# A change to a kernel

A Trainium2 kernel in raw Bass. Each change is traced through the code before it is run; then its result is given, and at the end why.

## The kernel

This version passes the check below. Parts that the changes do not touch are left out, as marked.

~~~python
import concourse.bass as bass
from concourse import mybir
from contextlib import ExitStack
fp32 = mybir.dt.float32
bf16 = mybir.dt.bfloat16
i32 = mybir.dt.int32
ALU = mybir.AluOpType
ACT = mybir.ActivationFunctionType
AX = mybir.AxisListType
P = 128
D = 64
H = 4
C = H * D
K = 8
UT = 2
BU = 6
PRE = 3
BC = 7
# ... lines 19 to 23 left out
PARTS = 3
EARLY = 2
RW = C + D + 2
NR_BUF = 4
# ... lines 28 to 36 left out
class Sizes:
    def __init__(self, nodes, edges):
        self.N, self.E = nodes, edges
        self.NB = -(-nodes // (P * BC)) * BC
        self.HB = self.NB + 1
# ... lines 42 to 48 left out
        first = self.NG // 2 // NR_BUF * NR_BUF
        self.groups = (first, self.NG - first)
        units = [(g * P * K + self.HB * (P * UT - 1)) // (P * UT) for g in self.groups]
        self.its = [-(-u // BU) | 1 for u in units]
        self.NUH = [n * BU for n in self.its]
# ... lines 54 to 57 left out
        self.NR = self.NB * GB
# ... lines 59 to 65 left out
def span(a, w):
    return slice(a, a + w) if isinstance(a, int) else bass.ds(a, w)
def wait(eng, semaphore, value):
    if not isinstance(value, int) or value > 0:
        eng.wait_ge(semaphore, value)
def rounds(eng, n, emit, start=0):
    if n - start > 0:
        emit(start)
    if n - start > 2:
        with eng.Fori(start + 1, n - 1) as i:
            emit(i)
    if n - start > 1:
        emit(n - 1)
# ... lines 79 to 84 left out
def paired_parts(eng, counts, emit):
    first = 0
    for h, n in enumerate(counts):
        def two(i, first=first, h=h):
# ... lines 89 to 99 left out
        ins = eng.activation(dist[:, k, :], iota, ACT.Abs, bias=minus(k))
# ... lines 101 to 103 left out
def gnn_kernel(nc, x, src, dst, ea, W, att, bias, gamma, beta, W1, b1, W2, b2, out):
    z = Sizes(x.shape[0], src.shape[0])
    NB, HB = z.NB, z.HB
# ... lines 107 to 109 left out
    def own(name):
        used[name] = used.get(name, 0) + 1
        return name if used[name] == 1 else f"{name}_{used[name]}"
    def sb(ctx, name, shape, dt, side=None):
        return ctx.enter_context(nc.sbuf_tensor(own(name), shape, dt, side=side))
    def ps(ctx, name, shape, dt):
        return ctx.enter_context(nc.psum_tensor(own(name), shape, dt))
    def sem(ctx, name):
        if ctx not in stages:
            stages[ctx] = []
            ctx.callback(give_back, ctx)
        stages[ctx].append(nc.alloc_semaphore(own(name)))
        return stages[ctx][-1]
# ... lines 123 to 125 left out
    with top:
        m = {"x_in": x}
        m["rows"] = [nc.dram_tensor(f"rows{h}", (P * n, RW), fp32).ap() for h, n in enumerate(z.TTR)]
# ... lines 129 to 139 left out
        m["ident"] = sb(top, "ident", [P, P], fp32)
# ... lines 141 to 152 left out
        m["xn"] = sb(top, "xn", [P, NB, D], fp32)
        m["hi_dst"] = sb(top, "hi_dst", [P, z.NG * K], bf16)
        m["lo"] = sb(top, "lo", [P, z.NG * K], fp32)
        m["src"] = sb(top, "src", [P, z.NG * K], i32)
        with ExitStack() as lists:
            m["ioc"] = sb(lists, "ioc", [P, z.GC], fp16)
            m["hi_src"] = sb(lists, "hi_src", [P, z.NG * K], bf16)
            m["ends"] = sb(lists, "ends", [P, z.NG * K, 2], fp32)
            m["dst"] = sb(lists, "dst", [P, z.NG * K], i32)
            m["codes"] = sb(lists, "codes", [P, z.NR], fp32)
# ... lines 163 to 168 stand in the diff
        with ExitStack() as edge:
            m["nloA"] = sb(edge, "nloA", [P, z.TT], fp32)
            m["alpha"] = sb(edge, "alpha", [P, H, z.TT], fp32)
            m["top"] = sb(edge, "top", [P, H], fp32)
            half_stage(nc, z, m, sb, ps, sem, att)
            degree_stage(nc, z, m, sb, ps, sem)
            with nc.If(nc.values_load(m["flag"][0:1, 0:1], min_val=0, max_val=1)):
                edge_stage(nc, z, m, sb, ps, sem, att, W)
# ... lines 177 to 180 left out
            m["parts0"] = sb(top, "parts0", [P, NB, PARTS, D], bf16, side="right")
            softmax_stage(nc, z, m, sb, ps, sem, gamma, beta)
            with nc.If(nc.values_load(m["flag"][0:1, 1:2], min_val=0, max_val=1)):
# ... lines 184 to 188 left out
        with nc.If(nc.values_load(m["flag"][0:1, 0:1], min_val=0, max_val=1)):
            with ExitStack() as conv:
# ... lines 191 to 193 left out
                for n, (w, b) in enumerate(((W1, b1), (W2, b2))):
# ... lines 195 to 199 left out
def key_stage(nc, z, m, sb, ps, sem, x, src, dst):
    NB, HB, NG, T = z.NB, z.HB, z.NG, z.NG * K
    with ExitStack() as ctx:
# ... lines 203 to 213 left out
        flat = sb(ctx, "flat", [P, T + 1], i32)
# ... lines 215 to 233 left out
        blank = sb(ctx, "blanktail", [P, 5 * UT, RW], fp32)
# ... lines 235 to 253 left out
        blanked, filled_rows, leaning = sem(ctx, "blanked"), sem(ctx, "filled_tail"), sem(ctx, "leaning")
        tallied_b = sem(ctx, "tallied_b")
        x_in = sem(ctx, "x_in")
        filled = sem(ctx, "filled")
# ... lines 258 to 271 left out
        block = ctx.enter_context(nc.Block())
        body = (NG - 1) * P * K
        cut = z.groups[0] * K
# ... lines 275 to 289 left out
        def _(eng):
            eng.wait_ge(cleared, 4)
            rows = dst[0:rows_flat * T].rearrange("(p t) -> p t", t=T)
            tail = dst[rows_flat * T:z.E].rearrange("(o t) -> o t", o=1)
            eng.dma_start(flat[0:rows_flat, 0:T], rows).then_inc(flat_in, 16)
            eng.dma_start(flat[rows_flat:rows_flat + 1, 0:tail_flat], tail).then_inc(flat_in, 16)
            with nc.allow_non_contiguous_dma(reason="one number of each row"):
                eng.dma_start(flat[0:rows_flat - 1, T:T + 1], rows[1:rows_flat, 0:1]).then_inc(flat_in, 16)
                eng.dma_start(flat[rows_flat - 1:rows_flat, T:T + 1], tail[:, 0:1]).then_inc(flat_in, 16)
# ... lines 299 to 303 left out
            if z.N % P:
                eng.dma_start(m["xn"][0:z.N % P, whole, :], x[whole * P:z.N, :]).then_inc(x_in, 16)
# ... lines 306 to 308 left out
            for n, at in enumerate((0, z.NUH[0])):
                eng.dma_start(m["blkS"][0:1, 0, at:at + z.NUH[n]], m["blk"][n:n + 1, 0:z.NUH[n]]).then_inc(blk_out, 16)
# ... lines 311 to 314 left out
        def _(eng):
            eng.wait_ge(cleared, 4)
            eng.dma_start(m["pairs"][NG * P * K:, :].rearrange("(p k) c -> p k c", k=GT), none[:, :, :])\
               .then_inc(filled, 16)
# ... lines 319 to 328 left out
            eng.wait_ge(filled, 16)
            eng.wait_ge(pairs_out, 16)
        @block.gpsimd
        def _(eng):
            eng.memset(key[:, :, :], NB * P).then_inc(cleared, 1)
            eng.memset(m["xn"][:, :, :], 0.0).then_inc(cleared, 1)
            eng.memset(none[:, :, :], -1.0).then_inc(cleared, 1)
            eng.memset(flat[:, :], NB * P).then_inc(cleared, 1)
# ... lines 337 to 352 left out
            eng.memset(blank[:, :, :], 0.0).then_inc(blanked, 1)
            eng.wait_ge(blanked, 1)
            eng.memset(blank[:, :, C + D:C + D + 1], 1.0).then_inc(blanked, 1)
# ... lines 356 to 359 left out
            for h in range(2):
                tail_rows = m["rows"][h].rearrange("(u p k) c -> p u (k c)", p=P, k=UT)
                for u in range(z.groups[h] * K // UT, z.NUH[h], 5):
                    n = min(5, z.NUH[h] - u)
                    eng.dma_start(tail_rows[:, u:u + n, :],
                                  blank[:, 0:n * UT, :].rearrange("p (u k) c -> p u (k c)", k=UT))\
                       .then_inc(filled_rows, 16)
                    many += 16
            eng.wait_ge(filled_rows, many)
        @block.vector
        def _(eng):
            eng.wait_ge(made, 9)
            c = Count()
            eng.tensor_scalar(m["ident"][:, :], m["io128"][:, :], m["pidx"][:, 0:1], None,
                              ALU.is_equal).then_inc(v, c.up() and 1)
# ... lines 375 to 390 left out
            eng.tensor_scalar(flatl[:, :], flat[:, 0:T], EXACT - 1, None, ALU.bitwise_and).then_inc(v, c.up() and 1)
            eng.tensor_scalar(eighth[:, :], flat[:, 0:T], 3, None, ALU.arith_shift_right).then_inc(v, c.up() and 1)
# ... lines 393 to 395 left out
            eng.tensor_tensor(order[:, :], flat[:, 0:T], flat[:, 1:T + 1], ALU.is_gt).then_inc(v, c.up() and 1)
            eng.wait_ge(v, c.n)
            eng.tensor_reduce(disorder[:, :], order[:, :], AX.X, ALU.add).then_inc(v, c.up() and 1)
            eng.tensor_scalar(rel[:, :], eighth[:, :], base8[:, 0:1], None, ALU.subtract).then_inc(v, c.up() and 1)
# ... lines 400 to 409 left out
            eng.tensor_tensor(each8[:, 1:REL], upto[:, 1:REL], upto[:, 0:REL - 1], ALU.subtract).then_inc(v, c.up() and 1)
# ... lines 411 to 433 left out
            eng.tensor_tensor(m["lo"][:, :], tmp[:, 1, :], neg[:, 1, :], ALU.add).then_inc(v, c.up() and 1)
            eng.scalar_tensor_tensor(m["ends"][:, :, 0], tmp[:, 0, :], -1.0, neg[:, 0, :], ALU.mult,
                                     ALU.subtract).then_inc(v, c.up() and 1)
# ... lines 437 to 451 left out
            eng.tensor_tensor(wide[:, :], pse[1][:, 0:NG], wide[:, :], ALU.subtract).then_inc(v, c.up() and 1)
# ... lines 453 to 467 left out
            eng.tensor_tensor(many8[:, 0:z.NR - 1], startf[:, 1:z.NR], startf[:, 0:z.NR - 1],
                              ALU.subtract).then_inc(v, c.up() and 1)
            eng.wait_ge(v, c.n)
            eng.tensor_reduce(full8[:, :], many8[:, 0:z.NR - 1], AX.X, ALU.max).then_inc(v, c.up() and 1)
# ... lines 472 to 485 left out
            eng.tensor_tensor(cnt[:, :, 0:HB - 1], cum[:, :, 0:HB - 1], cum[:, :, 1:HB],
                              ALU.subtract).then_inc(v, c.up() and 1)
# ... lines 488 to 504 left out
            eng.tensor_tensor(spare[:, :, :], spare[:, :, :], incl[0:1, 0:2, :], ALU.subtract).then_inc(v, c.up() and 1)
# ... lines 506 to 508 left out
            eng.scalar_tensor_tensor(m["lastu"][0:1, :, :], spare[:, :, :], -1.0, incl[0:1, 0:2, :], ALU.add,
                                     ALU.add).then_inc(v, c.up() and 1)
            eng.tensor_tensor(cnt[:, :, :], incl[:, :, :], uni[:, :, :], ALU.subtract).then_inc(v, c.up() and 1)
# ... lines 512 to 541 left out
def tally_stage(nc, z, m, sb, ps, sem):
    HB, NG = z.HB, z.NG
# ... lines 544 to 558 left out
        block = ctx.enter_context(nc.Block())
        @block.sync
        def _(eng):
            eng.wait_ge(blk_ready, 1)
            eng.dma_start(m["blk"][2:3, :].rearrange("n (p c) -> p (n c)", c=z.UC), blki[:, :]).then_inc(blk_out, 16)
            eng.wait_ge(blk_out, 16)
            eng.dma_start(m["blkS"][0:1, 1, 0:z.NUD], m["blk"][2:3, 0:z.NUD]).then_inc(blk_out, 16)
            eng.wait_ge(blk_out, 32)
        @block.gpsimd
        def _(eng):
            eng.iota(uidx[:, :], [[1, z.UC]], base=0, channel_multiplier=z.UC,
                     allow_small_or_imprecise_dtypes=True).then_inc(made, 1)
# ... lines 571 to 610 left out
def spread_stage(nc, z, m, sb, ps, sem, ea):
    NB, HB, NG = z.NB, z.HB, z.NG
    PW = PARTS * WIN
    LO = C + D
    with ExitStack() as ctx:
        rows = [sb(ctx, f"rowS{s}", [P, K, RW], fp32) for s in range(NR_BUF)]
        idx = [sb(ctx, f"idx{s}", [P, K], i32) for s in range(NR_BUF)]
# ... lines 618 to 629 left out
        turned = ps(ctx, "turnedS", [P, K // 2, P], fp32)
# ... lines 631 to 636 left out
        sent = [sem(ctx, f"sent{s}") for s in range(NR_BUF)]
        low_in = [sem(ctx, f"low_in{j}") for j in range(2)]
        win_in = [sem(ctx, f"win_in{j}") for j in range(2)]
        pair_in, cols_made, built, copied = ([sem(ctx, f"{n}{q}") for q in range(GQ)] for n in (
            "pair_in", "cols_made", "built", "copied"))
        oh_ready, ohT_made, ranked, summed, idx_ready, turned_ready, evacuated = (sem(ctx, n) for n in (
            "oh_ready", "ohT_made", "ranked", "summed", "idx_ready", "turned_ready", "evacuated"))
        pre_ready, exp_done, out_ready = ([sem(ctx, f"{n}S{h}") for h in range(2)] for n in (
# ... lines 645 to 650 stand in the diff
        last = ea[(NG - 1) * P * K:z.E, :]
        low_g = m["dlow"].rearrange("p t -> (p t)").rearrange("(g o e) -> g o e", o=1, e=P * K)
        def step(b, s):
            return NR_BUF * b + s
        def later(b, s, d):
            return b + (s + d) // NR_BUF, (s + d) % NR_BUF
        def ea_landed(b, s):
# ... lines 658 to 664 left out
        def turns(b, s):
            return NR_BUF // 2 * b + s // 2
        def closes(b, s):
            return s == 1 and (not isinstance(b, int) or 0 < b <= NB)
        def by_half(eng, emit):
            cut = z.groups[0] // NR_BUF
            rounds(eng, cut, lambda b: emit(b, 0))
            rounds(eng, NB, lambda b: emit(b, 1), cut)
        def after(eng, emit):
            for t in range(NR_BUF * NB, NG):
                emit(t // NR_BUF, t % NR_BUF)
        @block.sync
        def _(eng):
# ... lines 678 to 692 left out
            def load_low(b, s):
# ... lines 694 to 696 left out
                a = low_g[t] if isinstance(t, int) else low_g[bass.ds(t, 1)].rearrange("a o e -> (a o) e")
                eng.dma_start(low[j][0:PW, :], a.to_broadcast([PW, P * K])).then_inc(low_in[j], 16)
            def load_window(b, s):
                j = s % 2
                t = step(b, s)
                d = eng.value_load(m["dst"][0:1, span(t * K, 1)], min_val=0, max_val=z.N - 1)
                wait(eng, pre_ready[1], t - 1)
                eng.dma_start(win[j][0:PW, :], m["ptab"][bass.ds(d * PARTS, PW), :]).then_inc(win_in[j], 16)
            def load_pairs(b, s, q):
                t = step(b, s)
                e = eng.value_load(m["startS"][0:1, span(t * GQ + q, 1)], min_val=0, max_val=NG * P * K)
                wait(eng, cols_made[q], t)
                eng.dma_start(pair[q][:, :, :].rearrange("p k c -> p (k c)"),
                              m["pairs"][bass.ds(e, GT * P), :].rearrange("(p k) c -> p (k c)", k=GT))\
# ... lines 711 to 718 left out
                    load_pairs(*near, 0)
                    load_pairs(*near, 1)
                if exists(*two):
                    load_window(*two)
                if more:
                    load_pairs(*near, 2)
                    load_pairs(*near, 3)
# ... lines 726 to 738 stand in the diff
            def scatter(b, s, h=1):
                t = step(b, s)
                eng.wait_ge(ea_kept, t + 1)
                eng.wait_ge(idx_ready, t + 1)
                for part in range(2):
                    eng.wait_ge(out_ready[part], t + 1)
                    eng.sem_inc(begun, 1)
                    for k in range(part * K // 2, (part + 1) * K // 2):
                        eng.indirect_dma_start(
                            out=m["rows"][h], out_offset=bass.IndirectOffsetOnAxis(ap=idx[s][:, k:k + 1], axis=0),
                            in_=rows[s][:, k, :], in_offset=None).then_inc(sent[s], 16)
                    if part == 0 and exists(*later(b, s, 1)):
                        eng.wait_ge(pre_ready[0], t + 2)
# ... lines 752 to 758 stand in the diff
        @block.vector
        def _(eng):
            steps = 2
            def hots(b, s):
                j = s % 2
                t = step(b, s)
                wait(eng, ranked, t - 1)
# ... lines 766 to 776 left out
            def rank(b, s, h, between):
# ... lines 778 to 780 left out
                def own(ins, k):
                    ins.then_inc(v, count.up() and 1)
                    between(k)
                    eng.wait_ge(v, t * steps + count.n)
                wait(eng, sent[s], b * 16 * K)
                eng.tensor_copy(rows[s][:, :, LO:RW], m["ends"][:, span(t * K, K), :])
                eng.wait_ge(ranked, t + 1)
                own(eng.tensor_tensor(
# ... lines 789 to 831 left out
            def blocks(b, h):
                for s in range(NR_BUF):
                    body(b, s, h)
# ... lines 835 to 842 left out
        def _(eng):
            def keep(b, s, q, u):
# ... lines 845 to 853 left out
                eng.activation(cnts[u][:, :, GQ * s + q, :], psa[r][:, 0:z.GC].rearrange("p (t d) -> p t d", d=GD),
                               ACT.Copy).then_inc(copied[q], 1)
# ... lines 856 to 865 left out
            def evacuate(b, s):
# ... lines 867 to 869 left out
                eng.activation(eaT[s % 2][:, :, :], turned[:, :, :], ACT.Copy).then_inc(evacuated, 1)
                wait(eng, sent[s], b * 16 * K)
                eng.wait_ge(ea_in[s % 2], ea_landed(b, s))
                eng.activation(rows[s][:, :, C:C + D], eaS[s % 2][:, :, :], ACT.Copy).then_inc(ea_kept, 1)
# ... lines 874 to 906 left out
        def _(eng):
            def turn(b, s):
                t = step(b, s)
                eng.wait_ge(ea_in[s % 2], ea_landed(b, s))
                wait(eng, evacuated, t)
                for g in range(K // 2):
                    mm = eng.transpose(turned[:, g, :], eaS[s % 2][:, 2 * g:2 * g + 2, :].rearrange("p k d -> p (k d)"), m["ident"][:, :])
                mm.then_inc(turned_ready, 1)
# ... lines 915 to 989 left out
def sort_stage(nc, z, m, sb, ps, sem):
    HB, NG, T = z.HB, z.NG, z.NG * K
    n_sort = NG // 2
    with ExitStack() as ctx:
        rows = [sb(ctx, f"rowD{j}", [P, K, 2], fp32) for j in range(2)]
# ... lines 995 to 1007 left out
        filled, fill_ready = sem(ctx, "filled_d"), sem(ctx, "filld_ready")
# ... lines 1009 to 1016 left out
        block = ctx.enter_context(nc.Block())
        @block.sync
        def _(eng):
            eng.wait_ge(fill_ready, 2)
            eng.dma_start(m["rows_d"].rearrange("(p t) c -> p t c", p=P), filld[:, :, :]).then_inc(filled, 16)
        @block.gpsimd
        def _(eng):
            eng.memset(filld[:, :, 0:1], 0.0).then_inc(fill_ready, 1)
            eng.memset(filld[:, :, 1:2], -1.0).then_inc(fill_ready, 1)
            eng.wait_ge(filled, 16)
            def scatter(i):
                for j in range(2):
                    eng.wait_ge(idx_ready[j], i + 1)
                    eng.sem_inc(begun, 1)
                    for k in range(K):
                        eng.indirect_dma_start(
                            out=m["rows_d"], out_offset=bass.IndirectOffsetOnAxis(ap=idx[j][:, k:k + 1], axis=0),
                            in_=rows[j][:, k, :], in_offset=None).then_inc(sent[j], 16)
# ... lines 1035 to 1038 left out
        def _(eng):
# ... lines 1040 to 1051 left out
            def rank(i, j):
                g = (2 * i + j) * K
                step = Count()
                def own(ins):
                    ins.then_inc(v, step.up() and 1)
                    eng.wait_ge(v, (i * 2 + j) * steps + step.n)
                wait(eng, sent[j], i * 16 * K)
                eng.tensor_copy(rows[j][:, :, 0].bitcast(i32), m["src"][:, span(g, K)])
                eng.tensor_copy(rows[j][:, :, 1], m["lo"][:, span(g, K)])
# ... lines 1061 to 1076 left out
            eng.tensor_copy(lob[:, :], m["lo"][:, :]).then_inc(lob_ready, 1)
# ... lines 1078 to 1108 left out
def chunk_transform(nc, z, ctx, sb, ps, sem, m, name, source, w_sb, w_dma, cols, finish, each=None, set_up=None):
    xc = sb(ctx, f"{name}_xc", [P, BC, D], fp32)
    xT = sb(ctx, f"{name}_xT", [D, BC * P], fp32)
    psT = [ps(ctx, f"{name}_psT{n}", [P, 512], fp32) for n in range(2)]
    nb = -(-BC * cols // 512)
    psW = [ps(ctx, f"{name}_psW{n}", [P, 512], fp32) for n in range(nb)]
    per = 512 // cols
    copied, turned, turned_sb, times, finished, w_in, begun = (
        sem(ctx, f"{name}_{s}") for s in ("copied", "turned", "evac", "times", "finished", "w_in", "begun"))
    block = ctx.enter_context(nc.Block())
    first = 4
# ... lines 1120 to 1125 left out
        def _(eng):
            eng.sem_inc(joined, 1)
# ... lines 1128 to 1134 left out
    def _(eng):
        w_dma(eng, w_in)
        if each:
            for i in range(n_it):
                eng.wait_ge(finished, i + 1)
                each(eng, i)
    @block.scalar
    def _(eng):
        def chunk(i):
            wait(eng, turned, i)
            eng.activation(xc[:, :, :].rearrange("p b d -> p (b d)"),
                           source[:, :, :].rearrange("p b d -> p (b d)")[:, span(i * BC * D, BC * D)],
                           ACT.Copy).then_inc(copied, 1)
            eng.wait_ge(turned, i + 1)
            wait(eng, times, i)
            eng.activation(xT[:, 0:first * P], psT[0][0:D, 0:first * P], ACT.Copy)
            eng.activation(xT[:, first * P:BC * P], psT[1][0:D, 0:(BC - first) * P], ACT.Copy).then_inc(turned_sb, 1)
        over(eng, chunk)
    @block.tensor
    def _(eng):
        def chunk(i):
# ... lines 1156 to 1158 left out
            for b in range(BC):
                q = 0 if b < first else 1
                o = (b - (first if q else 0)) * P
                mm = eng.transpose(psT[q][0:D, o:o + P], xc[:, b, :], m["ident"][:, :])
            mm.then_inc(turned, 1)
            eng.wait_ge(turned_sb, i + 1)
            wait(eng, finished, i)
            for b in range(BC):
                mm = eng.matmul(psW[b // per][:, b % per * cols:(b % per + 1) * cols], xT[:, b * P:(b + 1) * P],
                                w_sb, start=True, stop=True)
            mm.then_inc(times, 1)
        eng.wait_ge(w_in, 16)
        over(eng, chunk)
    @block.vector
    def _(eng):
        def chunk(i):
# ... lines 1175 to 1249 stand in the diff
    with ExitStack() as ctx:
        P3 = sb(ctx, "P3h", [P, HB, PARTS, C], bf16)
        buf = [sb(ctx, f"bufh{j}", [P, UT, 2, RW], fp32) for j in range(BU)]
        one = [sb(ctx, f"one{q}", [P, UT, P], bf16) for q in range(PRE)]
        eaC = [sb(ctx, f"eaC{q}", [P, UT, D], fp32) for q in range(2)]
        eaT = [sb(ctx, f"eaTh{q}", [P, P], fp32) for q in range(2)]
        oneT = [sb(ctx, f"oneT{q}", [P, UT * P], bf16) for q in range(2)]
# ... lines 1257 to 1259 left out
        sums = sb(ctx, "sums", [P, BU * UT * H], fp32)
        turned = [ps(ctx, f"turned{q}", [P, 512], fp32) for q in range(2)]
        psx = [t[:, 0:P] for t in turned]
        pso = [t[:, UT * P:UT * P + UT * P // 2].bitcast(bf16) for t in turned]
# ... lines 1264 to 1274 left out
        block = ctx.enter_context(nc.Block())
        rows = [r.rearrange("(u p k) c -> u p k c", p=P, k=UT) for r in m["rows"]]
# ... lines 1277 to 1282 left out
        def _(eng):
            eng.dma_start(P3[:, :, :, :].rearrange("p b n c -> p b (n c)"),
                          m["ptab"].rearrange("(b p n) c -> p b (n c)", p=P, n=PARTS)).then_inc(parts_in, 16)
            for n in range(2):
                eng.dma_start(attb[:, 1 - n, :, :], att[:, :, n * D:(n + 1) * D].to_broadcast([P, H, D]))\
                   .then_inc(att_in, 16)
            def body(i, h):
                for j in range(BU):
                    wait(eng, sp_read[j], i)
                    eng.dma_start(buf[j][:, :, 0, :], tiles(i, j, h)).then_inc(row_in[j], 16)
            paired_parts(eng, z.its, body)
# ... lines 1294 to 1310 left out
        def _(eng):
# ... lines 1312 to 1318 left out
            def finish(i, j):
# ... lines 1320 to 1347 left out
        def _(eng):
            def evacuate(i, j):
# ... lines 1350 to 1353 left out
                eng.activation(eaT[q][:, :], psx[q], ACT.Copy).then_inc(x_evac[j], 1)
                eng.activation(oneT[q][:, :], pso[q], ACT.Copy).then_inc(o_evac[j], 1)
# ... lines 1356 to 1377 left out
        def _(eng):
            def turn(i, j):
# ... lines 1380 to 1388 left out
                eng.transpose(psx[q], eaC[q][:, :, :].rearrange("p k d -> p (k d)"), m["ident"][:, :]).then_inc(x_turned[j], 1)
# ... lines 1390 to 1413 left out
def edge_stage(nc, z, m, sb, ps, sem, att, W):
    HB, NU = z.HB, z.NU
    n_it = NU // BU
    with ExitStack() as ctx:
        P3 = sb(ctx, "P3g", [P, HB, PARTS, C], bf16)
        Wsb = sb(ctx, "Wg", [P, C], fp32)
        buf = [sb(ctx, f"buf{j}", [P, UT, 2 * D + 2], fp32) for j in range(BU)]
        one = [sb(ctx, f"one{q}", [P, UT, P], bf16) for q in range(PRE)]
# ... lines 1422 to 1428 left out
        sums = sb(ctx, "sums", [P, BU * UT * H], fp32)
        turned = [ps(ctx, f"turned{q}", [P, 512], fp32) for q in range(2)]
# ... lines 1431 to 1445 left out
        block = ctx.enter_context(nc.Block())
        rows = [r.rearrange("(u p k) c -> u p k c", p=P, k=UT) for r in m["rows"]]
# ... lines 1448 to 1453 left out
        def _(eng):
            eng.dma_start(Wsb[:, :], W).then_inc(parts_in, 16)
            eng.dma_start(P3[:, :, :, :].rearrange("p b n c -> p b (n c)"),
                          m["ptab"].rearrange("(b p n) c -> p b (n c)", p=P, n=PARTS)).then_inc(parts_in, 16)
# ... lines 1458 to 1460 left out
            def load(i, j, h):
                wait(eng, x_turned[j], i)
                wait(eng, lo_kept[j], i)
                eng.dma_start(buf[j][:, :, D:2 * D + 2], tiles(i, j, h)[:, :, C:RW]).then_inc(row_in[j], 16)
# ... lines 1465 to 1481 left out
        def _(eng):
            def gather(i, h):
                for j in range(BU):
                    eng.wait_ge(row_in[j], (i + 1) * 16)
                    eng.sem_inc(begun, 1)
                    for k in range(UT):
                        eng.indirect_dma_start(
                            out=buf[j][:, k, 0:D], out_offset=None, in_=m["x_in"],
                            in_offset=bass.IndirectOffsetOnAxis(
                                ap=buf[j][:, k, 2 * D + 1:2 * D + 2].bitcast(i32), axis=0)).then_inc(got[j], 16)
            paired_parts(eng, z.its, gather)
        @block.vector
        def _(eng):
# ... lines 1495 to 1502 left out
            def finish(i, j):
# ... lines 1504 to 1536 left out
        def _(eng):
# ... lines 1538 to 1546 left out
            def evacuate(i, j):
# ... lines 1548 to 1551 left out
                eng.activation(xeT[q][:, :], psx[q], ACT.Copy).then_inc(x_evac[j], 1)
# ... lines 1553 to 1578 left out
        def _(eng):
            def turn(i, j):
# ... lines 1581 to 1647 left out
            sem(ctx, f"sm_{s}") for s in ("sums", "centred", "squares", "var", "root", "capped", "maxima", "diag"))
        across = sem(ctx, "sm_across")
        block = ctx.enter_context(nc.Block())
        @block.sync
        def _(eng):
            for n, g in enumerate((gamma, beta)):
                eng.dma_start(gb[:, n, :], g.rearrange("(o h) -> o h", o=1).to_broadcast([P, H])).then_inc(par_in, 16)
# ... lines 1655 to 1678 left out
        def _(eng):
            eng.wait_ge(sums_ready, 1)
            eng.matmul(psS[0][:, 0:H], m["onesf"][:, :], msum[:, :], start=True, stop=True).then_inc(across, 1)
            eng.wait_ge(squares_ready, H)
            eng.matmul(psS[1][:, 0:H], m["onesf"][:, :], sq[:, :], start=True, stop=True).then_inc(across, 1)
            eng.wait_ge(maxima, 1)
            eng.transpose(psS[2][0:H, 0:P], pmax[:, :], m["ident"][:, :]).then_inc(across, 1)
            eng.wait_ge(diag, 1)
            eng.matmul(psS[3][:, 0:H], m["onesf"][0:H, :], dg[:, :], start=True, stop=True).then_inc(across, 1)
# ... lines 1688 to 1725 left out
            eng.tensor_scalar(dg[:, :], m["ident"][0:H, 0:H], gmax[:, 0:1], None, ALU.mult).then_inc(diag, 1)
# ... lines 1727 to 1730 left out
def node_max_stage(nc, z, m, sb, ps, sem):
    A = m["alpha"]
    with ExitStack() as ctx:
# ... lines 1734 to 1740 left out
        cleared, picked, turned, taken, maxed = (sem(ctx, f"nm_{s}") for s in (
# ... lines 1742 to 1746 left out
        block = ctx.enter_context(nc.Block())
        @block.gpsimd
        def _(eng):
            eng.memset(mx[:, :, :], 0.0).then_inc(cleared, 1)
        @block.sync
        def _(eng):
            eng.wait_ge(off, z.TT)
        @block.scalar
        def _(eng):
            def keep(i):
                for k in range(UT):
                    t = i * UT + k
                    eng.wait_ge(hot_turned, t + 1)
                    eng.activation(hotT[:, :], psp[:, 0, :], ACT.Copy).then_inc(hot_kept, 1)
            rounds(eng, z.NU, keep)
# ... lines 1762 to 1795 left out
        def _(eng):
            def turn(i):
                for k in range(UT):
                    t = i * UT + k
                    eng.wait_ge(picked, t + 1)
                    for h in range(H):
                        mm = eng.transpose(psp[:, h, :], pick[:, h, :], m["ident"][:, :])
                    mm.then_inc(turned, 1)
# ... lines 1804 to 1821 left out
        block = ctx.enter_context(nc.Block())
        @block.sync
        def _(eng):
            eng.dma_start(bb[:, :], bias.rearrange("(o d) -> o d", o=1).to_broadcast([P, D])).then_inc(bias_in, 16)
        @block.gpsimd
        def _(eng):
            eng.memset(m["acc"][:, :, :], 0.0).then_inc(cleared, 1)
        @block.vector
        def _(eng):
            eng.tensor_scalar(less[:, :], m["top"][:, :], -1.0, None, ALU.mult).then_inc(negated, 1)
            eng.wait_ge(bias_in, 16)
            x = m["xn"][:, :, :]
            eng.tensor_tensor(x, x, bb[:, None, :].to_broadcast([P, z.NB, D]), ALU.add).then_inc(biased, 1)
        @block.scalar
        def _(eng):
            eng.wait_ge(negated, 1)
            for h in range(H):
                eng.activation(A[:, h, :], A[:, h, :], ACT.Exp, bias=less[:, h:h + 1]).then_inc(exp_done, 1)
def message_stage(nc, z, m, sb, ps, sem):
    n_it = z.NU // BU
    with ExitStack() as ctx:
# ... lines 1843 to 1845 left out
        one = [sb(ctx, f"onem{q}", [P, UT, P], fp32) for q in range(ND)]
# ... lines 1847 to 1859 left out
        block = ctx.enter_context(nc.Block())
        rows = [r.rearrange("(u p k) c -> u p k c", p=P, k=UT) for r in m["rows"]]
# ... lines 1862 to 1867 left out
        def _(eng):
            def load(i, h):
                for j in range(BU):
                    wait(eng, oj_used[j], i)
                    eng.dma_start(oj[j][:, :, :, :].rearrange("p k h d -> p k (h d)"),
                                  tiles(i, j, h)[:, :, 0:C]).then_inc(oj_in[j], 16)
            paired_parts(eng, z.its, load)
# ... lines 1875 to 1991 left out
def node_stage(nc, z, m, sb, ps, sem, w):
    NB, n_it = z.NB, z.NB // BC
    acc, x, parts = m["acc"], m["xn"], m["parts0"]
    PW = (BC // 2) * P
    with ExitStack() as ctx:
# ... lines 1997 to 2004 left out
        xT = sb(ctx, "xT0", [P, PW + P], fp32)
        mean, ssq, var, rs, tt = (sb(ctx, f"ln0_{s}", [P, NB], fp32) for s in ("mean", "ssq", "var", "rs", "tt"))
        psT = ps(ctx, "psT0", [P, 512], fp32)
        psW = ps(ctx, "psW0", [P, 512], fp32)
# ... lines 2009 to 2013 left out
        turned, xT_ready, times, gs_ready, hi, rest1, mid, rest2, lo = (
            sem(ctx, f"node_{s}") for s in ("turned", "xT", "times", "gs", "hi", "rest1", "mid", "rest2", "lo"))
        w_zero, w_in, adj_in = sem(ctx, "w0_zero"), sem(ctx, "w0_in"), sem(ctx, "adj_early")
        block = ctx.enter_context(nc.Block())
        def own(c):
            return slice(c * BC, (c + 1) * BC)
# ... lines 2020 to 2026 left out
        def _(eng):
            eng.wait_ge(w_zero, 1)
            for j in range(2):
                eng.dma_start(wd[j * D:(j + 1) * D, j * D:(j + 1) * D], w).then_inc(w_in, 16)
            for j in range(EARLY):
                eng.dma_start(m["early"][j][:, :, :].rearrange("p s d -> p (s d)"), m["adj"][j]).then_inc(adj_in, 16)
            eng.wait_ge(adj_in, 16 * EARLY)
        @block.gpsimd
        def _(eng):
            eng.memset(wd[:, :], 0.0).then_inc(w_zero, 1)
            eng.wait_ge(rec_ready, 1)
            for c in range(n_it):
                wait(eng, head23, c)
                wait(eng, taken23, c - 1)
                eng.tensor_tensor(by3[:, :, :], head(c, 3), weight(c, 3), ALU.mult).then_inc(added23, 1)
                eng.tensor_tensor(by2[c % 2][:, :, :], head(c, 2), weight(c, 2), ALU.mult).then_inc(added23, 1)
                eng.wait_ge(added23, 2 * c + 2)
                eng.tensor_tensor(by2[c % 2][:, :, :], by2[c % 2][:, :, :], by3[:, :, :], ALU.add)\
                   .then_inc(head23, 1)
        @block.scalar
        def _(eng):
# ... lines 2048 to 2064 left out
            def keep_turned(c):
                eng.wait_ge(turned, c + 1)
                wait(eng, times, c)
                eng.activation(xT[:, 0:PW], psT[:, 0:PW], ACT.Copy)
                eng.activation(xT[0:D, PW:PW + P], psT[0:D, PW:PW + P], ACT.Copy).then_inc(xT_ready, 1)
# ... lines 2070 to 2158 left out
def conv_stage(nc, z, m, sb, ps, sem, b1, w, b2, out):
    NB, n_it = z.NB, z.NB // BC
    PW = (BC // 2) * P
    OPEN = 4
    with ExitStack() as ctx:
# ... lines 2164 to 2167 left out
        own = sb(ctx, "own", [P, BC, D], fp32)
# ... lines 2169 to 2172 left out
        xT = sb(ctx, "xT1", [P, PW + P], fp32)
# ... lines 2174 to 2176 left out
        psT = ps(ctx, "psT1", [P, 512], fp32)
        psW = ps(ctx, "psW1", [P, 512], fp32)
        v = sem(ctx, "v_conv")
        adj_in, summed, kept = ([sem(ctx, f"{s}_{j}") for j in range(BC)] for s in ("adj_in", "z_summed", "z_kept"))
        closed, turned, xT_ready, times, gs_ready, parted, var_ready, root, normed = (
            sem(ctx, f"conv_{s}") for s in ("closed", "turned", "xT", "times", "gs", "parted", "var", "root", "normed"))
        w_zero, w_in, b_in, out_done = (sem(ctx, f"conv_{s}") for s in ("w_zero", "w_in", "b_in", "out_done"))
        block = ctx.enter_context(nc.Block())
# ... lines 2185 to 2211 left out
        def _(eng):
            eng.memset(wd[:, :], 0.0).then_inc(w_zero, 1)
        @block.scalar
        def _(eng):
            def keep_turned(i):
                eng.wait_ge(turned, i + 1)
                wait(eng, times, i)
                eng.activation(xT[:, 0:PW], psT[:, 0:PW], ACT.Copy)
                eng.activation(xT[0:D, PW:PW + P], psT[0:D, PW:PW + P], ACT.Copy).then_inc(xT_ready, 1)
# ... lines 2221 to 2237 left out
        def _(eng):
# ... lines 2239 to 2253 left out
            def turn(c):
                eng.wait_ge(closed, c + 1)
                wait(eng, xT_ready, c)
                for p in range(BC // 2):
                    eng.transpose(psT[:, p * P:(p + 1) * P], xc[:, 2 * p:2 * p + 2, :].rearrange("p b d -> p (b d)"),
                                  m["ident"][:, :])
                eng.transpose(psT[0:D, PW:PW + P], xc[:, BC - 1, :], m["ident"][:, :]).then_inc(turned, 1)
# ... lines 2261 to 2267 left out
            def first(i):
# ... lines 2269 to 2298 left out
        def _(eng):
# ... lines 2300 to 2309 left out
            def close(n, i):
# ... lines 2311 to 2316 left out
                ins = eng.tensor_tensor(xc[:, :, :], z_, bias[n][:, None, :].to_broadcast([P, BC, D]), ALU.add)
# ... lines 2318 to 2334 left out
                done(eng.scalar_tensor_tensor(x_, x_, 0.0, mine(m["xn"], i), ALU.max, ALU.add))
# ... lines 2336 to 2363 left out
def transform_stage(nc, z, m, sb, ps, sem, n, w):
    with ExitStack() as ctx:
        wsb = sb(ctx, f"w{n}sb", [D, D], fp32)
        source = m["xn"] if n == 0 else m["hn"]
        def finish(eng, i, psW, finished):
            eng.tensor_tensor(m["gs"][:, span(i * BC, BC), :], psW[0][:, 0:BC * D].rearrange("p (b d) -> p b d", d=D),
                              m["dinv"][:, span(i * BC, BC)][:, :, None].to_broadcast([P, BC, D]),
                              ALU.mult).then_inc(finished, 1)
        def w_dma(eng, w_in):
            eng.dma_start(wsb[:, :], w).then_inc(w_in, 16)
# ... lines 2374 to 2383 left out
        block = ctx.enter_context(nc.Block())
        @block.scalar
        def _(eng):
            eng.wait_ge(ready, 1)
            eng.activation(m["dinv"][:, :], m["deg"][:, :], ACT.Sqrt).then_inc(root, 1)
        @block.tensor
        def _(eng):
            eng.wait_ge(bad_ready, 1)
            eng.matmul(psb[:, 0:1], m["onesf"][:, :], m["bad"][:, :], start=True, stop=True).then_inc(bad_sum, 1)
# ... lines 2393 to 2417 left out
        one = [sb(ctx, f"oneg{n}{q}", [P, UT, P], fp32) for q in range(2)]
# ... lines 2419 to 2424 left out
        block = ctx.enter_context(nc.Block())
# ... lines 2426 to 2433 left out
        def _(eng):
            eng.dma_start(m["gtab"][n].rearrange("(b p) d -> p b d", p=P), m["gs"][:, :, :]).then_inc(wrote, 16)
            eng.dma_start(rd[:, :, :], m["rows_d"].rearrange("(p t) c -> p t c", p=P)).then_inc(rd_in, 16)
            eng.wait_ge(wrote, 16)
        @block.scalar
        def _(eng):
            eng.wait_ge(rd_in, 16)
            def emit(i, a):
                for j in range(BU):
                    wait(eng, got[a * BU + j], i * 16 * UT)
                t = (2 * i + a) * BU * UT
                eng.copy(idx[a][:, :], rd[:, span(t, BU * UT), 0].bitcast(i32)).then_inc(idx_ready[a], 1)
            bodies(eng, emit)
# ... lines 2447 to 2504 left out
    NB = z.NB
# ... lines 2506 to 2511 left out
        block = ctx.enter_context(nc.Block())
        hn, x = m["hn"][:, :, :], m["xn"][:, :, :]
        @block.sync
        def _(eng):
            eng.dma_start(bb[:, :], b.rearrange("(o d) -> o d", o=1).to_broadcast([P, D])).then_inc(b_in, 16)
            if n:
                eng.wait_ge(normed, 1)
                whole = z.N // P
                eng.dma_start(out[0:whole * P, :].rearrange("(b p) d -> p b d", p=P), m["hn"][:, 0:whole, :])\
                   .then_inc(out_done, 16)
                if z.N % P:
                    eng.dma_start(out[whole * P:z.N, :], m["hn"][0:z.N % P, whole, :]).then_inc(out_done, 16)
                eng.wait_ge(out_done, 32 if z.N % P else 16)
        @block.scalar
        def _(eng):
            if n:
                norm.scalar(eng)
# ... lines 2529 to 2560 left out
~~~

## The check

Each version is built for the chip and then run in the instruction-level simulator with its race detector on. The run must end, and the outputs must be finite and agree with the reference within bounds. A version can fail by a data race, a semaphore race, a deadlock, NaN or inf, wrong values, a read of memory that it has not written, or a refusal by the build. The simulator fills memory that was never written with NaN and refuses most reads of bytes that still belong to an earlier tile.

## Change 1, to the kernel above

~~~diff
--- before.py
+++ after.py
@@ -163,6 +163,7 @@
             m["wsc"] = sb(lists, "wsc", [P, z.NG], fp32)
             m["lastu"] = sb(lists, "lastu", [1, 2, HB], i32)
             m["startS"] = sb(lists, "startS", [1, z.NR], i32)
+            m["fill"] = sb(lists, "fill", [P, UT, RW], fp32)
             key_stage(nc, z, m, sb, ps, sem, x, src, dst)
             table_stage(nc, z, m, sb, ps, sem, W)
             spread_stage(nc, z, m, sb, ps, sem, ea)
@@ -645,6 +646,10 @@
             "pre_ready", "exp_done", "out_ready"))
         deg_ready = sem(ctx, "deg_ready")
         stored = [sem(ctx, f"adj_stored{u}") for u in range(2)]
+        filled = sem(ctx, "filled_second")
+        cut = z.groups[0] // NR_BUF
+        each = -(-HB // cut)
+        fill_rows = [r.rearrange("(u p k) c -> p u (k c)", p=P, k=UT) for r in m["rows"]]
         block = ctx.enter_context(nc.Block())
         full, tail = z.rem // K, z.rem % K
         ea_g = ea[0:(NG - 1) * P * K, :].rearrange("(g p k) d -> g p k d", p=P, k=K)
@@ -726,13 +731,19 @@
             def blocks(b):
                 for s in range(NR_BUF):
                     body(b, s)
+            def blocks_and_fills(b):
+                blocks(b)
+                for j in range(each):
+                    fill_last(eng, z, m, fill_rows, m["fill"], 1, each * b + j, filled)
             for s in range(2):
                 load_ea(0, s)
                 load_low(0, s)
                 load_window(0, s)
             for q in range(GQ):
                 load_pairs(0, 0, q)
-            rounds(eng, NB, blocks)
+            assert each * cut == HB
+            rounds(eng, cut, blocks_and_fills)
+            rounds(eng, NB, blocks, cut)
             after(eng, body)
         @block.gpsimd
         def _(eng):
@@ -752,7 +763,9 @@
             def blocks(b, h):
                 for s in range(NR_BUF):
                     scatter(b, s, h)
-            by_half(eng, blocks)
+            rounds(eng, cut, lambda b: blocks(b, 0))
+            eng.wait_ge(filled, 16 * HB)
+            rounds(eng, NB, lambda b: blocks(b, 1), cut)
             after(eng, scatter)
             for s in range(NR_BUF):
                 eng.wait_ge(sent[s], (NG + NR_BUF - 1 - s) // NR_BUF * 16 * K)
@@ -1175,75 +1188,125 @@
             eng.wait_ge(times, i + 1)
             finish(eng, i, psW, finished)
         over(eng, chunk)
+def fill_last(eng, z, m, rows, fill, h, b, filled):
+    u = eng.value_load(m["lastu"][0:1, h, span(b, 1)], min_val=0, max_val=z.NUH[h] + z.HB - 1)
+    eng.dma_start(rows[h][:, bass.ds(u, 1), :],
+                  fill[:, :, :].rearrange("p (o k) c -> p o (k c)", o=1)).then_inc(filled, 16)
 def table_stage(nc, z, m, sb, ps, sem, W):
-    HB = z.HB
+    NB, HB = z.NB, z.HB
+    NP = -(-NB // 2)
+    PER, NBITS, NT, NW, NR = 4, 3, 2, 4, 3
+    n_chunk = -(-NP // PER)
     with ExitStack() as ctx:
         Wsb = sb(ctx, "Wsb", [P, C], fp32)
-        part = sb(ctx, "part", [P, BC * C], fp32)
-        bits = [sb(ctx, f"bits{j}", [P, BC, PARTS, C], bf16) for j in range(2)]
+        xT = [sb(ctx, f"tab_xT{q}", [P, P], fp32) for q in range(NT)]
+        part = [sb(ctx, f"part{q}", [P, 2, C], fp32) for q in range(NR)]
+        bits = [sb(ctx, f"bits{q}", [P, 2 * PER, PARTS, C], bf16) for q in range(NBITS)]
         blank = sb(ctx, "blank", [P, PARTS * C], bf16)
-        fill = sb(ctx, "fill", [P, UT, RW], fp32)
-        v = sem(ctx, "v_tab")
-        spilled = [sem(ctx, f"spilled{j}") for j in range(2)]
-        half_in = sem(ctx, "half_in")
-        zeroed, filled = sem(ctx, "zeroed"), sem(ctx, "filled_rows")
-        per = 512 // C * C
+        fill = m["fill"]
+        psT = [ps(ctx, f"tab_psT{q}", [P, 512], fp32) for q in range(NT)]
+        psW = [ps(ctx, f"tab_psW{q}", [P, 2, C], fp32) for q in range(NW)]
+        turned, xT_ready, times, hi, rest1, mid, rest2, lo = (
+            sem(ctx, f"tab_{n}") for n in ("turned", "xT", "times", "hi", "rest1", "mid", "rest2", "lo"))
+        spilled = [sem(ctx, f"spilled{q}") for q in range(NBITS)]
+        w_in, half_in, zeroed, filled, blank_out = (
+            sem(ctx, n) for n in ("tab_w_in", "half_in", "zeroed", "filled_rows", "blank_out"))
+        block = ctx.enter_context(nc.Block())
         table = m["ptab"].rearrange("(b p n) c -> p b (n c)", p=P, n=PARTS)
         rows = [r.rearrange("(u p k) c -> p u (k c)", p=P, k=UT) for r in m["rows"]]
-        def finish(eng, i, psW, finished):
-            j = i % 2
-            own = bits[j][:, :, :, :]
-            def cols(n, q, w):
-                return own[:, q * 2:q * 2 + w // C, n, :]
-            def flat(t, w):
-                return t.rearrange("p (b c) -> p b c", c=C)
-            widths = [min(per, BC * C - q * per) for q in range(len(psW))]
-            nq = len(psW)
-            wait(eng, spilled[j], i // 2 * 16)
-            for q, w in enumerate(widths):
-                eng.tensor_copy(cols(0, q, w), flat(psW[q][:, 0:w], w)).then_inc(v, 1)
-            eng.wait_ge(v, i * 4 * nq + nq)
-            for q, w in enumerate(widths):
-                eng.tensor_tensor(flat(part[:, q * per:q * per + w], w), flat(psW[q][:, 0:w], w), cols(0, q, w),
-                                  ALU.subtract).then_inc(v, 1)
-            eng.wait_ge(v, i * 4 * nq + 2 * nq)
-            for q, w in enumerate(widths):
-                eng.tensor_copy(cols(1, q, w), flat(part[:, q * per:q * per + w], w)).then_inc(v, 1)
-            eng.wait_ge(v, i * 4 * nq + 3 * nq)
-            for q, w in enumerate(widths):
-                eng.tensor_tensor(flat(part[:, q * per:q * per + w], w), flat(part[:, q * per:q * per + w], w),
-                                  cols(1, q, w), ALU.subtract).then_inc(v, 1)
-            eng.wait_ge(v, i * 4 * nq + 4 * nq)
-            for q, w in enumerate(widths):
-                ins = eng.tensor_copy(cols(2, q, w), flat(part[:, q * per:q * per + w], w))
-            ins.then_inc(finished, 1)
-        def each(eng, i):
-            eng.dma_start(table[:, i * BC:(i + 1) * BC, :],
-                          bits[i % 2][:, :, :, :].rearrange("p b n c -> p b (n c)")).then_inc(spilled[i % 2], 16)
-            if i == z.NB // BC - 1:
-                for j in range(2):
-                    eng.wait_ge(spilled[j], 16 * ((i + 2 - j) // 2))
-                eng.wait_ge(half_in, 32)
-        def w_dma(eng, w_in):
-            eng.dma_start(Wsb[:, :], W).then_inc(w_in, 16)
+        def width(p):
+            return min(2, NB - 2 * p)
+        def own(p, n):
+            o = p % PER * 2
+            return bits[p // PER % NBITS][:, o:o + width(p), n, :]
+        def left(p):
+            return part[p % NR][:, 0:width(p), :]
+        @block.sync
+        def _(eng):
+            for j in range(2):
+                eng.dma_start(Wsb[j * D:(j + 1) * D, :], W[0:D, :]).then_inc(w_in, 16)
             for j in range(2):
                 eng.dma_start(m["W2d"][j * D:(j + 1) * D, :], W[D:2 * D, :]).then_inc(half_in, 16)
-        def set_up(block):
-            @block.gpsimd
-            def _(eng):
-                eng.memset(blank[:, :], 0.0).then_inc(zeroed, 1)
-                eng.memset(fill[:, :, :], 0.0).then_inc(zeroed, 1)
-                eng.wait_ge(zeroed, 2)
-                eng.memset(fill[:, :, C + D:C + D + 1], 1.0).then_inc(zeroed, 1)
-                eng.wait_ge(zeroed, 3)
-                eng.dma_start(table[:, z.NB, :], blank[:, :]).then_inc(filled, 16)
-                for h in range(2):
-                    for b in range(HB):
-                        u = eng.value_load(m["lastu"][0:1, h, b:b + 1], min_val=0, max_val=z.NUH[h] + HB - 1)
-                        eng.dma_start(rows[h][:, bass.ds(u, 1), :],
-                                      fill[:, :, :].rearrange("p (o k) c -> p o (k c)", o=1)).then_inc(filled, 16)
-                eng.wait_ge(filled, 16 * (1 + 2 * HB))
-        chunk_transform(nc, z, ctx, sb, ps, sem, m, "tab", m["xn"], Wsb[0:D, :], w_dma, C, finish, each, set_up)
+            eng.wait_ge(zeroed, 3)
+            eng.dma_start(table[:, NB, :], blank[:, :]).then_inc(blank_out, 16)
+            for c in range(n_chunk):
+                first, end = c * PER * 2, min((c + 1) * PER * 2, NB)
+                eng.wait_ge(lo, min((c + 1) * PER, NP))
+                eng.dma_start(table[:, first:end, :],
+                              bits[c % NBITS][:, 0:end - first, :, :].rearrange("p b n c -> p b (n c)"))\
+                   .then_inc(spilled[c % NBITS], 16)
+            for q in range(NBITS):
+                eng.wait_ge(spilled[q], 16 * ((n_chunk + NBITS - 1 - q) // NBITS))
+            eng.wait_ge(half_in, 32)
+            eng.wait_ge(blank_out, 16)
+        @block.gpsimd
+        def _(eng):
+            eng.memset(fill[:, :, :], 0.0).then_inc(zeroed, 1)
+            eng.memset(blank[:, :], 0.0).then_inc(zeroed, 1)
+            eng.wait_ge(zeroed, 2)
+            eng.memset(fill[:, :, C + D:C + D + 1], 1.0).then_inc(zeroed, 1)
+            eng.wait_ge(zeroed, 3)
+            for b in range(HB):
+                fill_last(eng, z, m, rows, fill, 0, b, filled)
+            eng.wait_ge(filled, 16 * HB)
+        @block.tensor
+        def _(eng):
+            def turn(p):
+                wait(eng, xT_ready, p - NT + 1)
+                eng.transpose(psT[p % NT][0:width(p) * D, 0:P],
+                              m["xn"][:, 2 * p:2 * p + width(p), :].rearrange("p b d -> p (b d)"), m["ident"][:, :])\
+                   .then_inc(turned, 1)
+            eng.wait_ge(w_in, 32)
+            for p in range(NT):
+                turn(p)
+            for p in range(NP):
+                eng.wait_ge(xT_ready, p + 1)
+                wait(eng, rest1, p - NW + 1)
+                for j in range(width(p)):
+                    mm = eng.matmul(psW[p % NW][:, j, :], xT[p % NT][j * D:(j + 1) * D, :],
+                                    Wsb[j * D:(j + 1) * D, :], start=True, stop=True)
+                mm.then_inc(times, 1)
+                if p + NT < NP:
+                    turn(p + NT)
+        @block.scalar
+        def _(eng):
+            def keep_turned(p):
+                eng.wait_ge(turned, p + 1)
+                wait(eng, times, p - NT + 1)
+                w = width(p) * D
+                eng.activation(xT[p % NT][0:w, :], psT[p % NT][0:w, 0:P], ACT.Copy).then_inc(xT_ready, 1)
+            def cast_hi(p):
+                if p % PER == 0:
+                    c = p // PER
+                    wait(eng, spilled[c % NBITS], c // NBITS * 16)
+                eng.wait_ge(times, p + 1)
+                eng.activation(own(p, 0), psW[p % NW][:, 0:width(p), :], ACT.Copy).then_inc(hi, 1)
+            def cast_mid(p):
+                eng.wait_ge(rest1, p + 1)
+                eng.activation(own(p, 1), left(p), ACT.Copy).then_inc(mid, 1)
+            for s in range(NP + 2):
+                if s < NP:
+                    keep_turned(s)
+                if 0 <= s - 1 < NP:
+                    cast_hi(s - 1)
+                if 0 <= s - 2 < NP:
+                    cast_mid(s - 2)
+        @block.vector
+        def _(eng):
+            def subtract_hi(p):
+                eng.wait_ge(hi, p + 1)
+                wait(eng, lo, p - NR + 1)
+                eng.tensor_tensor(left(p), psW[p % NW][:, 0:width(p), :], own(p, 0), ALU.subtract).then_inc(rest1, 1)
+            def subtract_mid(p):
+                eng.wait_ge(mid, p + 1)
+                eng.tensor_tensor(left(p), left(p), own(p, 1), ALU.subtract).then_inc(rest2, 1)
+                eng.wait_ge(rest2, p + 1)
+                eng.tensor_copy(own(p, 2), left(p)).then_inc(lo, 1)
+            for s in range(NP + 1):
+                if s < NP:
+                    subtract_hi(s)
+                if s >= 1:
+                    subtract_mid(s - 1)
 def half_stage(nc, z, m, sb, ps, sem, att):
     HB, NU = z.HB, z.NU
     n_it = NU // BU
~~~

### Trace

1. The diff in order.
 - Top level: `m["fill"]` [P, 2, 322] fp32 is allocated in `lists`, before `key_stage`.
 - Spread set-up: new semaphore `filled_second`, names `cut`, `each`, and the view `fill_rows`.
 - Spread sync: the first `cut` rounds also issue `each` fill DMAs into `rows[1]`; the remaining rounds follow.
 - Spread gpsimd: a `filled` wait stands between the h=0 and h=1 scatters.
 - `fill_last`: one register-addressed DMA from `fill` to unit `lastu[h, b]`.
 - `table_stage`: `chunk_transform` is replaced by a five-engine pipeline over pairs of blocks, with PSUM `psT` x2 and `psW` x4, SBUF `xT`, `part`, `bits`, and eight compute semaphores. It fills only `rows[0]`.

2. Who writes `fill` before the spread reads it? In `table_stage`, `fill = m["fill"]`. Gpsimd clears it, waits `zeroed` 2, writes column C+D as 1.0, then waits `zeroed` 3. The spread DMAs stand in a later Block. `lastu` is written in `key_stage` and lives in `lists`, as `fill` does. The bytes are written under the same name before any read.

3. Does the fill count come out? `assert each * cut == HB` demands exactness. The formula for NG and the inputs are left out. For example NB = 77, NG = 313 give `groups[0]` = 156, `cut` = 39, HB = 78, `each` = 2, and 2*39 = 78. The first trip uses b = 0, 1; a middle trip i = 20 uses 40, 41; the last, 38, uses 76, 77. With sizes that break this equality the assert would stop the build; the printed lines cannot settle the sizes, and the condition looks chosen for a known one. These numbers serve for the steps below.

4. Are `rows[1]` fills ordered against scatters? Scatter `blocks(b, 0)` writes only `rows[0]`. Before any h=1 scatter stands `eng.wait_ge(filled, 16 * HB)`, which is 1248, the sum of all 78 DMAs at 16 each. Only the full total meets it, so mixed partial completions cannot release it early. The Trainium skill on DMA says that only the full increment means the data landed, and here every DMA's increment is demanded. The tail writes of `key_stage` are waited with `filled_rows` there. `rows[0]` fills end with `eng.wait_ge(filled, 16 * HB)` in `table_stage`.

5. Can the new wait hang? Sync issues the last two fills after `body(38, 3)`. Its printed waits there are for `cols_made` of t = 156 and `pre_ready[1]` of about 156, which come from work on steps up to 155. Row buffers for those steps need `sent[s]` of at most 38*128, that is h=0 scatters. Gpsimd step 155 waits `pre_ready[0]` >= 157, which needs step 156's loads, issued in sync's body for 155 and before. Row slot 0 for step 156 needs `sent[0]` = 39*128, from steps up to 152, already issued. Nothing before the last fill needs an h=1 scatter. No cycle appears.

6. Did splitting sync's rounds change its trips? `rounds(eng, cut, ...)` gives 0, 1..37, 38; `rounds(eng, NB, blocks, cut)` gives 39, 40..75, 76. Every index is visited once. Register index `each * b + j` goes through `span` to `bass.ds`, and `load_pairs` already feeds `value_load` such an index on sync. `by_half` computes its own `cut`.

7. PSUM of the new table stage: `psT` is 2 KiB each and `psW` is 2*256*4 = 2 KiB each, so 2 + 4 = 6 banks of 8; the old stage took 2 + 4. Each 256-column matmul stays in one bank. The second `start=True` in a bank clears the bits of the first, but the first group has one matmul with `stop=True` and nothing accumulates afterwards, so its data stays.

8. Do the two matmuls of a pair collide? j = 0 uses partitions 0..63 and j = 1 uses 64..127 of `xT` and `Wsb`, both writing `psW[p % NW]`. The Trainium skill on PSUM warns that two TensorE writes from different row tiles into one bank and quadrant can raise a collision. Here K = 64 at different row starts, same bank, same quadrants, no wait between. This is a genuine hazard on silicon. Within one engine the instructions stand in program order, and the TensorE page states that matmuls start and complete in order; a simulator that follows instructions one at a time on an engine would see disjoint columns, ordered. It stays open as a chip hazard, doubtful as a failure of this check.

9. PE and scalar slots. `turn(p)` waits `xT_ready` >= p-1: for p = 2 it is 1, so slot 0 was evacuated. `keep_turned(2)` waits `times` >= 1, so matmul 0 has read `xT[0]`. Matmul p = 4 waits `rest1` >= 1; `subtract_hi(0)` itself waited `hi` >= 1, so both readers of `psW[0]` are done. Last pair 38 has width 1: transpose output 64 partitions, one matmul, slices 0:1. The transpose operand is 128 partitions by 64 columns.

10. Vector hazards. `subtract_hi(3)` writes `part[0]` after `lo` >= 1, when the copy of pair 0 ended. `subtract_mid(p)` reads `left(p)`, written by the same engine earlier; the wait on `mid` p+1 carries it, since `cast_mid` waited `rest1` p+1. It overwrites `left` after that scalar read. `rest2` separates the subtraction from the copy. The SBUF operands all start at partition 0.

11. `bits` slots. Chunk 3 (p = 12) waits `spilled[0]` >= 16, the store of chunk 0. That store waited `lo` >= 4, hence all three planes. The mid and low planes of pair 12 follow its `hi`. Chunk 9 holds blocks 72..76: first = 72, end = 77, pairs 36, 37, 38 at offsets 0, 2, 4:5; `lo` wait is min(40, 39) = 39. Final spills: q = 0 has 4 chunks (12 // 3 = 4), q = 1 has 11 // 3 = 3, q = 2 has 10 // 3 = 3. Each semaphore has one store in flight at a time.

12. Progress in the pipeline. Scalar iteration s does `keep_turned(s)`, `cast_hi(s-1)`, `cast_mid(s-2)`. Vector's `subtract_hi(s)` comes before `subtract_mid(s-1)`, which needs `mid` s from scalar iteration s+1, and that iteration issues `cast_hi(s)` first. Chunk waits at p = 12 need `lo` 4, reached long before. The last iterations, s = 39 and 40, drain hi(38), mid(37), mid(38); vector's s = 39 finishes pair 38.

13. Other operands. `Wsb` gets both halves from W[0:D], `w_in` 32 is awaited. `blank` goes out after `zeroed` 3 and is awaited. ACT Copy from PSUM fp32 to bf16 SBUF is a legal read and write. Space: `bits` 36864, `part` 6144 and small ones against the old 21504 and 7168, plus 2576 carried into the spread; the stage totals are left out.

14. Forecast: ordering, slots and counts close. The riskiest new access is the fills of `rows[1]` beside running scatters, closed by `eng.wait_ge(filled, 16 * HB)`. What remains is the row-tile pairing in one bank, the assert on unseen sizes, and space. The version is expected to pass.

Verdict before the run: it passes the check (chance of passing: 79 in 100).

### Result

The version failed with a data race.

~~~text
PsumBankConflict: PSUM bank conflict (core 0): PE WRITE(tab_psW0) and the earlier PE WRITE(tab_psW0) both use PSUM bank 2, partitions 0-31, and nothing orders them: the earlier instruction is PE instruction #30 and engine PE is only synchronized with PE instructions through #28. PSUM collision: two Tensor Engine matmuls from different row tiles (stationary operands at SBUF partitions 0 and 64, tiling mode 64x128) write the same PSUM bank quadrant (partitions 0-127 and 0-127) without ordering. The PE array runs different row tiles of one tiling mode concurrently; on trn2 this is NRT error 1004 (PSUM_COLLISION) at 4 or more fp32 columns per matmul and silently wrong sums at 1-2 columns.
Prior Instruction I-1313 :  PE Matmult wait:S[tab_xT]>=1 out=[dt.float32@tab_psW0_set:[[512, 128], [1, 256]]] in=[dt.float32@Wsb_set:[[256, 64], [1, 256]], dt.float32@tab_xT0_set:[[128, 64], [1, 128]]] start_tensor_calc=True stop_tensor_calc=True tile_size=(64, 128) tile_position=(0, 0) 
Current Instruction I-1314 :  PE Matmult out=[dt.float32@tab_psW0_set+256:[[512, 128], [1, 256]]] in=[dt.float32@Wsb_set+16384:[[256, 64], [1, 256]], dt.float32@tab_xT0_set+8192:[[128, 64], [1, 128]]] start_tensor_calc=True stop_tensor_calc=True tile_size=(64, 128) tile_position=(64, 0)  update:S[tab_times]++1
~~~

## Trying a fix

Step 8 found this fault: I-1313 and I-1314 are pair 0's matmuls for `j` = 0 and 1, stationary at partitions 0 and 64, both in `tab_psW0`, bank 2. The second must wait for the first's completion; six PSUM banks in use leave too few to separate every half.

~~~diff
--- before.py
+++ after.py
@@ -1207,6 +1207,6 @@
         psT = [ps(ctx, f"tab_psT{q}", [P, 512], fp32) for q in range(NT)]
         psW = [ps(ctx, f"tab_psW{q}", [P, 2, C], fp32) for q in range(NW)]
-        turned, xT_ready, times, hi, rest1, mid, rest2, lo = (
-            sem(ctx, f"tab_{n}") for n in ("turned", "xT", "times", "hi", "rest1", "mid", "rest2", "lo"))
+        turned, xT_ready, upper, times, hi, rest1, mid, rest2, lo = (
+            sem(ctx, f"tab_{n}") for n in ("turned", "xT", "upper", "times", "hi", "rest1", "mid", "rest2", "lo"))
         spilled = [sem(ctx, f"spilled{q}") for q in range(NBITS)]
         w_in, half_in, zeroed, filled, blank_out = (
@@ -1264,6 +1264,10 @@
                 wait(eng, rest1, p - NW + 1)
                 for j in range(width(p)):
+                    if j:
+                        eng.wait_ge(upper, p + 1)
                     mm = eng.matmul(psW[p % NW][:, j, :], xT[p % NT][j * D:(j + 1) * D, :],
                                     Wsb[j * D:(j + 1) * D, :], start=True, stop=True)
+                    if j + 1 < width(p):
+                        mm.then_inc(upper, 1)
                 mm.then_inc(times, 1)
                 if p + NT < NP:
~~~

Each two-block pair increments `upper` once on its first matmul, and its second waits for `p + 1`, so the two row tiles never write the bank together. A last pair of width 1 neither increments nor waits. Pairs next to each other use different banks, and reuse after four pairs waits on `rest1`. The cost is one more semaphore. The remaining risk is a fault later in the spread's fills, which this early stop may have hidden. Chance of passing: 88 in 100.

The patched version passed the check.

The pass bears out that pair 0's two matmuls lacked an order, and no second fault showed. The wait on `upper` cures it, though it was not run on a chip. It gives up the overlap of a pair's two row tiles. The try's "must wait" is too strong: a bank for each half would do as well. With `NW` at 4 that needs 4 * 2 + 2 = 10 banks, but three buffers would need 3 * 2 + 2 = 8, which fit.

## Why change 1 failed

The deciding rule is in the Trainium skill on PSUM: TensorE writes from different row tiles must not reach one bank and quadrant at the same time, disjoint columns or not, and software has to keep them apart. Before the change, `chunk_transform` took `Wsb[0:D, :]` and an `xT` of D partitions, so all its matmuls into `psW` used one row tile and queue order was enough.

A chip would be harmed: the skill page reports error 1004 at four or more fp32 columns, and these matmuls write 256. This kernel was not run on one.

The trace in hindsight. Step 8 found the exact place and called it "a genuine hazard on silicon", then set it aside: "a simulator that follows instructions one at a time on an engine would see disjoint columns, ordered". That was assumed about the checker, which runs with its race detector on and fails a version for a data race. Start-and-complete order on the queue does not keep the writes of two row tiles from overlapping; the message says that the array runs different row tiles of one tiling mode concurrently. The shape [P, 2, C] and the slices `j * D:(j + 1) * D` decided it before the run.

Step 7 saw both matmuls in one bank but tested only the `start=True` bits. Step 14 then forecast a pass with step 8 open. Its "ordering, slots and counts close" is false for the order of this pair, and its "riskiest new access", the fills of `rows[1]`, was not where the fault lay. The slot and count steps, 9 to 12, agree with the pass of the patched version, which also settles the assert and the space that steps 3 and 13 left open.

To carry over. When a change packs matmuls with K below 128 at different start partitions, check that outputs from different row tiles of one tiling mode lie in different PSUM banks or quadrants, or are separated by a wait or an explicit drain; disjoint columns and TensorE program order are not enough.
